# A change to a kernel

A Trainium2 kernel in raw Bass. Each change is traced through the code before it is run; then its result is given, and at the end why.

## The inputs

From the reference program:

~~~python
kernel_name = 'mk_adaln_d1_jaxref_r8_5e7944'
~~~

The reference program's inputs, by name, type and shape:

~~~text
L0_attn_x: float32 [16, 512, 128]
L0_attn_w_qkv: float32 [3072, 128]
L0_attn_w_out: float32 [128, 1024]
L0_ffn_Wqkv: float32 [384, 128]
L0_ffn_bqkv: float32 [384]
L0_ffn_Wo: float32 [128, 128]
L0_ffn_bo: float32 [128]
L0_ffn_g1: float32 [128]
L0_ffn_be1: float32 [128]
L0_ffn_g2: float32 [128]
L0_ffn_be2: float32 [128]
L0_ffn_Wg: float32 [8, 128]
L0_ffn_W1: float32 [8, 128, 512]
L0_ffn_b1: float32 [8, 512]
L0_ffn_W2: float32 [8, 512, 128]
L0_ffn_b2: float32 [8, 128]
L0_c: float32 [16, 128]
L0_wmod: float32 [128, 768]
~~~

## The kernel

This version passes the check below. Parts that the changes do not touch are left out, as marked.

~~~python
from contextlib import ExitStack
import concourse.bass as bass
from concourse import mybir
F32 = mybir.dt.float32
F32R = mybir.dt.float32r
BF = mybir.dt.bfloat16
I32 = mybir.dt.int32
U32 = mybir.dt.uint32
ALU = mybir.AluOpType
ACT = mybir.ActivationFunctionType
AX = mybir.AxisListType
P = 128
NB, T, C = 16, 512, 128
NH, G = 16, 8
NI = NB * G
NT = NB * T // P
NE, DF = 8, 512
NS = NT + NE
RW = 3 * C + 1
IX, XC, GC = C, C + 1, 2 * C + 1
STR = NB * T + P
OOB = 1 << 20
EPS = 1e-5
WK, NW = 96, T // 64
def program(nc, a, out, debug=None):
    x_d = a["x"].rearrange("(n p) c -> p n c", p=P)
    x1_d = nc.dram_tensor("x1_scratch", [T, NB, C], F32).ap()
    md_d = nc.dram_tensor("mod_scratch", [2, NB, 3 * C], F32).ap()
    xs_d = nc.dram_tensor("sorted_scratch", [NE * STR + NE * P, RW], F32).ap()
    top = ExitStack()
    with top:
        def sbt(ctx, name, shape, dt=F32):
            return ctx.enter_context(nc.sbuf_tensor(name, shape, dt))
        def sem(name):
            return top.enter_context(nc.semaphore(name))
        banks = [top.enter_context(nc.psum_tensor(f"bank{i}", [P, 512], F32)) for i in range(8)]
        ident = sbt(top, "ident", [P, P])
        identb = sbt(top, "identb", [P, P], BF)
        b1t = sbt(top, "b1t", [P, NE * 4])
        modp = sbt(top, "modp", [P, 3 * C])
        bc = sbt(top, "bc", [P, 6, C])
        wfa = sbt(top, "wfa", [P, 4 * C + NE + 3])
        con = sbt(top, "con", [P, 8 * NE + NS])
        rows = sbt(top, "rows", [P, NT], I32)
        trf = sbt(top, "trf", [P, 2 * P])
        bkf = sbt(top, "bkf", [P, P])
        s_l2 = sem("s_l2")
        s_pre = sem("a_pre")
        p1 = ExitStack()
        mod = sbt(p1, "mod", [P, NB, 3 * C])
        cos = sbt(p1, "cos", [P, T])
        sin = sbt(p1, "sin", [P, T])
# ... lines 53 to 57 left out
        zrow = sbt(p1, "zrow", [P, RW])
        xt = [sbt(p1, f"xt{n}", [P, 4, C]) for n in range(4)]
        hh = sbt(p1, "hh", [P, 4, C])
        xn = sbt(p1, "xn", [P, 4, C])
# ... lines 62 to 91 left out
        otl = [sbt(p1, f"otl{n}", [P, T], F32R) for n in range(2)]
        yt = sbt(p1, "yt", [P, T])
        x1 = [sbt(p1, f"x1{n}", [P, 4, C]) for n in range(2)]
        s_x = [sem(f"a_x{n}") for n in range(4)]
        s_ct = sem("a_ct")
# ... lines 97 to 125 left out
        s_xl = sem("a_xl")
        s_pj = sem("a_pj")
        s_rope = sem("a_rope")
        s_sw = [sem("a_sw0"), sem("a_sw1")]
        s_add = sem("a_add")
        s_sc = sem("a_sc")
        s_mx = sem("a_mx")
        s_exp = sem("a_exp")
        s_ri = sem("a_ri")
        s_nm = sem("a_nm")
        s_tr = sem("a_tr")
        s_te = sem("a_te")
        s_ve = sem("a_ve")
        s_vd = [sem(f"a_vd{n}") for n in range(4)]
        s_pv = sem("a_pv")
        s_ot = sem("a_ot")
        s_op = sem("a_op")
        s_y = sem("a_y")
        s_woh = sem("a_woh")
        s_wol = sem("a_wol")
        s_ol = sem("a_ol")
        s_yt = sem("a_yt")
        s_x1 = sem("a_xo")
        s_x1d = [sem("a_x1d0"), sem("a_x1d1")]
        PJ, SC, TR, OB, ACC = banks[0:2], banks[2:4], banks[4:6], banks[6], banks[7]
        LS, LE, LT, LV, LO, LY = 2, 3, 4, 5, 6, 9
        SLOTS = NI + LY
        plan = [("xn", 0)]
        for s in range(SLOTS):
            if s < NI:
                plan += [("rope", s, 0), ("rope", s, 1)]
            if s >= LY and (s - LY) % G == G - 1:
                plan.append(("yt", (s - LY) // G))
            if s < NI:
                if s % G == 6 and s // G + 1 < NB:
                    plan.append(("xn", s // G + 1))
                plan.append(("v", s))
        pj_use = {w: n for n, w in enumerate(plan)}
        def vd_count(n):
            return (32 if n % 4 == 3 else 48) * (n // 4 + 1)
        with nc.Block() as blk:
            @blk.sync
            def _(sp):
                def x_in(b):
                    sp.dma_start(xt[b % 4][:, :, :], x_d[:, 4 * b:4 * b + 4, :]).then_inc(s_x[b % 4], 16)
                x_in(0)
                sp.dma_start(ct[:, :], a["ct"]).then_inc(s_ct, 16)
                for n in range(2):
                    c = slice(384 * n, 384 * n + 384)
                    sp.dma_start(wmod[:, c], a["wmod"][:, c]).then_inc(s_wm[n], 16)
                    if n == 0:
                        sp.dma_start(ident[:, :], a["ident"]).then_inc(s_id, 16)
                for n in range(3):
                    c = slice(1024 * n, 1024 * n + 1024)
                    sp.dma_start(wf3[:, c], a["wqkv"][:, c]).then_inc(s_wf[n], 16)
                sp.dma_start(cos[:, :], a["cos"]).then_inc(s_cs, 16)
                sp.dma_start(sin[:, :], a["sin"]).then_inc(s_cs, 16)
                sp.dma_start(mf[:, :], a["masks"]).then_inc(s_mf, 16)
                for n in range(2):
                    sp.dma_start(x1[n][:, :, :], a["wo"][:, 4 * n:4 * n + 4, :]).then_inc(s_wo, 16)
                sp.dma_start(b1t[:, :], a["b1"]).then_inc(s_b1, 16)
                for b in range(1, 4):
                    x_in(b)
# ... lines 189 to 192 left out
                for b in range(2):
                    sp.dma_start(mod[:, b, :], md_d[0, b:b + 1, :].to_broadcast([P, 3 * C])).then_inc(s_md, 16)
                for s in range(SLOTS):
                    if s < NI:
                        sp.wait_ge(s_rope, 2 * s + 2)
                        if s >= 2:
                            sp.wait_ge(s_add, s - 1)
                        for k in range(4):
                            d, m = slice(32 * k, 32 * k + 32), slice(32 * (k ^ 1), 32 * (k ^ 1) + 32)
                            sp.dma_start(sw[s % 2][d, :, :], mm[s % 2][m, 1, :, :]).then_inc(s_sw[s % 2], 16)
                        half, j = divmod(s, 4)
                        v = vw[half % 2]
                        if half >= 2:
                            sp.wait_ge(s_pv, 4 * (half - 2) + 4)
                        else:
                            sp.wait_ge(s_zi, 1)
                            sp.wait_ge(s_wlo, 3)
                            sp.wait_ge(s_mk, 3)
                        sp.wait_ge(s_ve, s + 1)
                        sp.dma_start(v[32:96, 2 * j, :], vn[j][0:64, :]).then_inc(s_vd[j], 16)
                        sp.dma_start(v[0:96, 2 * j + 1, :], vn[j][32:128, :]).then_inc(s_vd[j], 16)
                        if j < 3:
                            sp.dma_start(v[0:32, 2 * j + 2, :], vn[j][96:128, :]).then_inc(s_vd[j], 16)
                    if s == NI - 8:
                        for dst, src in ((bc[:, :, :].rearrange("p a b -> p (a b)"), "bc"), (wfa, "fw"), (con, "con"),
                                         (rows, "rows"), (trf, "tri")):
                            sp.dma_start(dst[:, :], a[src]).then_inc(s_l2, 16)
                        sp.dma_start(bkf[:, :], a["blk"][:, 0:P]).then_inc(s_l2, 16)
                    if s == 0:
                        sp.wait_ge(s_gt, 14)
                        sp.dma_start(md_d[1], ms[:, 1, :]).then_inc(s_mp, 16)
                    if s % G == 3 and s // G + 2 < NB:
                        b = s // G + 2
                        sp.dma_start(mod[:, b, :], md_d[0, b:b + 1, :].to_broadcast([P, 3 * C])).then_inc(s_md, 16)
                    if s == NI - 7:
                        sp.wait_ge(s_mp, 32)
                        for r in range(P // NB):
                            sp.dma_start(modp[r * NB:(r + 1) * NB, :], md_d[1]).then_inc(s_mp, 16)
                    if s < NE:
                        sp.dma_start(xs_d[NE * STR + s * P:NE * STR + (s + 1) * P, :], zrow[:, :]).then_inc(s_pre, 16)
                    if s >= LY and (s - LY) % G == G - 1:
                        b = (s - LY) // G
                        sp.wait_ge(s_x1, b + 1)
                        sp.dma_start(x1_d.rearrange("(j p) b c -> b p j c", p=P)[b], x1[b % 2][:, :, :])\
                          .then_inc(s_x1d[b % 2], 16)
                        if b + 4 < NB:
                            x_in(b + 4)
                sp.wait_ge(s_x1d[0], 16 * (NB // 2))
                sp.wait_ge(s_x1d[1], 16 * (NB // 2))
                sp.wait_ge(s_pre, 16 * NE)
                sp.wait_ge(s_b1, 16)
                sp.wait_ge(s_mp, 32 + 16 * (P // NB))
            @blk.tensor
            def _(pe):
                def bank_of(w):
                    n = pj_use[w]
                    if n >= 2:
                        v = plan[n - 2]
                        if v[0] == "rope":
                            pe.wait_ge(s_rope, 2 * v[1] + v[2] + 1)
                        elif v[0] == "v":
                            pe.wait_ge(s_ve, v[1] + 1)
                        elif v[0] == "yt":
                            pe.wait_ge(s_y, v[1] + 1)
                        else:
                            pe.wait_ge(s_xl, v[1] + 1)
                    return PJ[n % 2]
                def to_columns(b):
                    dst = bank_of(("xn", b))
                    pe.wait_ge(s_xn, b + 1)
                    if b == 0:
                        pe.wait_ge(s_xr, 1)
                    for j in range(4):
                        ins = pe.transpose(dst[:, j * P:(j + 1) * P], xn[:, j, :], ident[:, :])
                    ins.then_inc(s_pj, 1)
                def values(n):
                    b, h, j = n // 8, n // 4 % 2, n % 4
                    o = 2048 + 512 * h
                    dst = bank_of(("v", n))
                    x0, x1_ = (t[b % 2][:, j * P:(j + 1) * P] for t in (xh, xl))
                    if n % 8 == 0:
                        pe.wait_ge(s_wlo, 3)
                        pe.wait_ge(s_xl, b + 1)
                    pe.matmul(dst[:, :], x0, wh[:, o:o + 512], start=True, stop=False)
                    pe.matmul(dst[:, :], x0, wl[:, o:o + 512], start=False, stop=False)
                    pe.matmul(dst[:, :], x1_, wh[:, o:o + 512], start=False, stop=True).then_inc(s_pj, 1)
                pe.wait_ge(s_si, 3)
                for n in range(2):
# ... lines 281 to 284 left out
                pe.wait_ge(s_gt, 2)
                pe.matmul(banks[4][:, 0:2 * C], ident[0:NB, 0:1].to_broadcast([NB, P]), ms[:, 0, 0:2 * C], start=True, stop=True)\
                    .then_inc(s_mb, 1)
                to_columns(0)
                for s in range(SLOTS):
                    if s < NI:
                        b, g = divmod(s, G)
                        if g == 0:
                            pe.wait_ge(s_xl, b + 1)
                        for j in range(2):
                            dst = bank_of(("rope", s, j))
                            o = j * NH * 64 + g * P
                            if s == 0:
                                pe.wait_ge(s_wlo, j + 1)
                            pe.matmul(dst[:, :], wh[:, o:o + P], xh[b % 2][:, :], start=True, stop=False)
                            pe.matmul(dst[:, :], wh[:, o:o + P], xl[b % 2][:, :], start=False, stop=False)
                            pe.matmul(dst[:, :], wl[:, o:o + P], xh[b % 2][:, :], start=False, stop=True).then_inc(s_pj, 1)
                    i = s - LO
                    if 0 <= i < NI:
                        b, g = divmod(i, G)
                        pe.wait_ge(s_ot, i + 1)
                        if i == 0:
                            pe.wait_ge(s_woh, 2)
                            pe.wait_ge(s_wol, 2)
                        if g == 0 and b:
                            pe.wait_ge(s_yt, b)
                        pe.matmul(ACC[:, :], woh[:, g, :], oth[i % 2][:, :], start=(g == 0), stop=False, skip_group_check=True)
                        pe.matmul(ACC[:, :], wol[:, g, :], oth[i % 2][:, :], start=False, stop=False, skip_group_check=True)
                        pe.wait_ge(s_ol, i + 1)
                        pe.matmul(ACC[:, :], woh[:, g, :], otl[i % 2][:, :], start=False, stop=(g == G - 1),
                                  skip_group_check=True).then_inc(s_op, 1)
                    i = s - LS
                    if 0 <= i < NI:
                        if i:
                            pe.wait_ge(s_mx, 2 * i)
                        pe.wait_ge(s_add, i + 1)
                        t = qk[i % 2]
                        for p in range(4):
                            for e in range(2):
                                w = 2 * p + e
                                for h in range(2):
                                    r = slice(64 * h, 64 * h + 64)
                                    ins = pe.matmul(SC[h][64 * e:64 * e + 64, p * WK:(p + 1) * WK],
                                                    t[r, 0, 32 + 64 * w:96 + 64 * w], t[r, 1, 64 * w:64 * w + WK],
                                                    start=True, stop=True, skip_group_check=True)
                        ins.then_inc(s_sc, 1)
                    i = s - LY
                    if 0 <= i < NI and i % G == G - 1:
                        b = i // G
                        dst = bank_of(("yt", b))
                        pe.wait_ge(s_yt, b + 1)
                        for j in range(4):
                            ins = pe.transpose(dst[:, j * P:(j + 1) * P], yt[:, j * P:(j + 1) * P], ident[:, :])
                        ins.then_inc(s_pj, 1)
                    if s < NI and s % G == 6 and s // G + 1 < NB:
                        to_columns(s // G + 1)
                    i = s - LV
                    if 0 <= i < NI:
                        half = i // 4
                        if i % 4 == 0:
                            for j in range(4):
                                pe.wait_ge(s_vd[j], vd_count(4 * half + j))
                        if i:
                            pe.wait_ge(s_ot, i)
                            pe.wait_ge(s_ol, i)
                        pe.wait_ge(s_te, 2 * i + 2)
                        for w in range(NW):
                            for h in range(2):
                                c = 128 * (i % 4) + 64 * h
                                ins = pe.matmul(OB[64 * h:64 * h + 64, 64 * w:64 * w + 64],
                                                vw[half % 2][:, w, c:c + 64], pT[i % 2][:, h, 64 * w:64 * w + 64],
                                                start=True, stop=True, skip_group_check=True)
                        ins.then_inc(s_pv, 1)
                    if s < NI:
                        values(s)
                    i = s - LT
                    if 0 <= i < NI:
                        pe.wait_ge(s_nm, i + 1)
                        if i == 0:
                            pe.wait_ge(s_hm, 2)
                        for h in range(2):
                            if i:
                                pe.wait_ge(s_te, 2 * i - 1 + h)
                            for p in range(4):
                                ins = pe.transpose(TR[h][0:WK, p * P:(p + 1) * P], pr[i % 2][:, h, p, :], ident[:, :])
                            ins.then_inc(s_tr, 1)
            @blk.vector
            def _(dve):
                n = [0]
                def link(ins):
                    n[0] += 1
                    ins.then_inc(s_dv, 1)
                    dve.wait_ge(s_dv, n[0])
                def layer_stats(b):
                    x = xt[b % 4]
                    dve.wait_ge(s_x[b % 4], 16 * (b // 4 + 1))
                    for j in range(4):
                        dve.bn_stats(st[:, j, :], x[:, j, :]).then_inc(s_st, 1)
                    dve.wait_ge(s_st, 8 * b + 4)
                    if b:
                        dve.wait_ge(s_hc, b)
                    for j in range(4):
                        dve.bn_aggr(mv[:, j, :], st[:, j, :]).then_inc(s_st, 1)
                def centre(b):
                    dve.wait_ge(s_ln, 2 * b + 2)
                    if b:
                        dve.wait_ge(s_xn, b)
                    for j in range(4):
                        ins = dve.tensor_scalar(hh[:, j, :], xt[b % 4][:, j, :], mv[:, j, 0:1], lnr[:, j:j + 1],
                                                ALU.subtract, ALU.mult)
                    ins.then_inc(s_hc, 1)
                def x_low(b):
                    dve.wait_ge(s_xh, b + 1)
                    dve.tensor_tensor(xl[b % 2][:, :], PJ[pj_use[("xn", b)] % 2][:, :], xh[b % 2][:, :].bitcast(F32),
                                      ALU.subtract).then_inc(s_xl, 1)
                layer_stats(0)
# ... lines 401 to 422 left out
                def w_low(k):
                    c = slice(1024 * k, 1024 * k + 1024)
                    dve.wait_ge(s_whi, k + 1)
                    if k == 0:
                        dve.scalar_tensor_tensor(out=wl[:, c], in0=wf3[:, c], scalar=-0.125, in1=wh[:, c].bitcast(F32),
                                                 op0=ALU.mult, op1=ALU.subtract).then_inc(s_wlo, 1)
                    else:
                        dve.tensor_tensor(wl[:, c], wf3[:, c], wh[:, c].bitcast(F32), ALU.subtract).then_inc(s_wlo, 1)
                centre(0)
                gates(0)
                dve.wait_ge(s_mb, 1)
                dve.wait_ge(s_hc, 1)
                dve.tensor_tensor(hh[:, :, :], hh[:, :, :], banks[4][:, C:2 * C].unsqueeze(1).to_broadcast([P, 4, C]), ALU.mult)\
                    .then_inc(s_hm, 1)
                dve.wait_ge(s_hm, 1)
                dve.tensor_tensor(hh[:, :, :], hh[:, :, :], banks[4][:, 0:C].unsqueeze(1).to_broadcast([P, 4, C]), ALU.add)\
                    .then_inc(s_hm, 1)
                dve.wait_ge(s_hm, 2)
# ... lines 441 to 454 left out
                dve.tensor_scalar(msk[0:64, 1, :], mf[0:64, 320:320 + WK], -1.0, None, ALU.mult).then_inc(s_mk, 1)
                dve.tensor_scalar(msk[64:128, :, :], mf[64:128, 384:384 + WK].unsqueeze(1).to_broadcast([64, 2, WK]),
                                  -1.0, None, ALU.mult).then_inc(s_mk, 1)
                dve.tensor_copy(identb[:, :], ident[:, :]).then_inc(s_mk, 1)
                layer_stats(1)
                for s in range(SLOTS):
                    for j in range(2):
                        if s < NI:
                            u = pj_use[("rope", s, j)]
                            dve.wait_ge(s_pj, u + 1)
                            if s == 0:
                                dve.wait_ge(s_cs, 32)
                            if s >= 2 and j == 0:
                                dve.wait_ge(s_add, s - 1)
                                dve.wait_ge(s_sw[s % 2], 64 * (s // 2))
                            dve.tensor_tensor(mm[s % 2][:, 0, j, :], PJ[u % 2][:, :], cos[:, :], ALU.mult)
                            dve.tensor_tensor(mm[s % 2][:, 1, j, :], PJ[u % 2][:, :], sin[:, :], ALU.mult)\
                                .then_inc(s_rope, 1)
                    i = s - LS
                    if 0 <= i < NI:
                        dve.wait_ge(s_sc, i + 1)
                        if i == 0:
                            dve.wait_ge(s_mk, 3)
                        if i >= 2:
                            dve.wait_ge(s_exp, 2 * i - 2)
                        for h in range(2):
                            for p in range(4):
                                ins = dve.tensor_tensor_reduce(ms_[i % 2][:, h, p, :], SC[h][:, p * WK:(p + 1) * WK],
                                                               msk[:, min(p, 1), :], 1.0, 3.0e38, ALU.add, ALU.min,
                                                               mn[i % 2][:, h, p:p + 1])
                            ins.then_inc(s_mx, 1)
                    if s % G == 6 and s // G + 1 < NB:
                        x_low(s // G + 1)
                    i = s - LO
                    if 0 <= i < NI and i % G == G - 1:
                        b = i // G
                        dve.wait_ge(s_op, i + 1)
                        if b:
                            dve.wait_ge(s_pj, pj_use[("yt", b - 1)] + 1)
                        dve.tensor_copy(yt[:, :], ACC[:, :]).then_inc(s_yt, 1)
                    i = s - LY
                    if 0 <= i < NI and i % G == G - 1:
                        b = i // G
                        u = pj_use[("yt", b)]
                        dve.wait_ge(s_pj, u + 1)
                        if b >= 2:
                            dve.wait_ge(s_x1d[b % 2], 16 * (b // 2))
                        dve.tensor_tensor(x1[b % 2][:, :, :], PJ[u % 2][:, :].rearrange("p (j c) -> p j c", j=4),
                                          mod[:, b:b + 1, 2 * C:].to_broadcast([P, 4, C]), ALU.mult).then_inc(s_y, 1)
                    i = s - LE
                    if 0 <= i < NI:
                        dve.wait_ge(s_exp, 2 * i + 2)
                        if i >= 2:
                            dve.wait_ge(s_nm, i - 1)
                        dve.reciprocal(ri[i % 2][:, :], sums[i % 2][:, :]).then_inc(s_ri, 1)
                    i = s - LV
                    if 0 <= i < NI:
                        dve.wait_ge(s_ot, i + 1)
                        if i >= 2:
                            dve.wait_ge(s_op, i - 1)
                        dve.tensor_tensor(otl[i % 2][:, :], OB[:, :], oth[i % 2][:, :].bitcast(F32), ALU.subtract)\
                            .then_inc(s_ol, 1)
                    if s in (2, 3):
                        m = s - 2
                        dve.wait_ge(s_woh, m + 1)
                        dve.tensor_tensor(wol[:, 4 * m:4 * m + 4, :], x1[m][:, :, :],
                                          woh[:, 4 * m:4 * m + 4, :].bitcast(F32), ALU.subtract).then_inc(s_wol, 1)
                    b, r = s // G + 1, s % G
                    if b < NB:
                        if r == 1:
                            centre(b)
                    if r == 7 and b + 1 < NB:
                        layer_stats(b + 1)
            @blk.gpsimd
            def _(pool):
# ... lines 530 to 532 left out
                def shape(b):
                    md = mod[:, b:b + 1, :]
                    pool.wait_ge(s_st, 8 * b + 8)
                    if b:
# ... lines 537 to 542 left out
                    pool.wait_ge(s_hc, b + 1)
                    pool.tensor_tensor(hh[:, :, :], hh[:, :, :], md[:, :, C:2 * C].to_broadcast([P, 4, C]), ALU.mult)\
                        .then_inc(s_hm, 1)
                    yield
                    pool.wait_ge(s_hm, 2 * b + 1)
                    pool.tensor_tensor(hh[:, :, :], hh[:, :, :], md[:, :, 0:C].to_broadcast([P, 4, C]), ALU.add)\
                        .then_inc(s_hm, 1)
                    yield
                def scale(b):
                    pool.wait_ge(s_sq, 4 * b + 4)
                    if b:
                        pool.wait_ge(s_xn, b)
                    pool.tensor_scalar(rms[:, :], ssq[:, :], 1.0 / C, 1e-6, ALU.mult, ALU.add).then_inc(s_rm, 1)
                    pool.wait_ge(s_rm, 2 * b + 1)
                    pool.tensor_tensor(rms[:, :], rms[:, :], nhalf[:, :], ALU.pow).then_inc(s_rm, 1)
# ... lines 558 to 569 left out
                sh = iter(())
                for s in range(SLOTS):
                    i = s - 1
                    if 0 <= i < NI:
                        pool.wait_ge(s_sw[i % 2], 64 * (i // 2 + 1))
                        if i >= 2:
                            pool.wait_ge(s_sc, i - 1)
                        pool.tensor_tensor(qk[i % 2][:, :, 32:], mm[i % 2][:, 0, :, :], sw[i % 2][:, :, :], ALU.add)\
                            .then_inc(s_add, 1)
                    i = s - LE
                    if 0 <= i < NI:
                        pool.wait_ge(s_ri, i + 1)
                        t = pr[i % 2][:, :, :, :].rearrange("p h w k -> p (h w) k")
                        pool.tensor_tensor(t, t, ri[i % 2][:, :].unsqueeze(2).to_broadcast([P, 8, WK]), ALU.mult)\
                            .then_inc(s_nm, 1)
                    b, r = s // G + 1, s % G
                    if b < NB:
                        if r == 0:
                            sh = shape(b)
                        if r < 3:
                            next(sh)
                        if r == 4:
                            scale(b)
                    i = s - LY
                    if 0 <= i < NI and i % G == G - 1:
                        b = i // G
                        pool.wait_ge(s_y, b + 1)
                        pool.tensor_tensor(x1[b % 2][:, :, :], x1[b % 2][:, :, :], xt[b % 4][:, :, :], ALU.add)\
                            .then_inc(s_x1, 1)
            @blk.scalar
            def _(act):
                def squares(b):
                    act.wait_ge(s_hm, 2 * b + 2)
                    if b:
                        act.wait_ge(s_rm, 2 * b - 1)
                    for j in range(4):
                        if b or j:
                            act.wait_ge(s_sq, 4 * b + j)
                        act.activation(sq[:, :], hh[:, j, :], ACT.Square, accum_out=ssq[:, j:j + 1]).then_inc(s_sq, 1)
                def scaled(b):
                    act.wait_ge(s_rm, 2 * b + 2)
                    if b:
                        act.wait_ge(s_pj, pj_use[("xn", b - 1)] + 1)
                    for j in range(4 if b else 2):
                        ins = act.activation(xn[:, j, :], hh[:, j, :], ACT.Copy, scale=rms[:, j:j + 1])
                    ins.then_inc(s_xn, 1)
                def x_high(b):
                    u = pj_use[("xn", b)]
                    act.wait_ge(s_pj, u + 1)
                    if b >= 2:
                        act.wait_ge(s_pj, pj_use[("rope", 8 * (b - 2) + 7, 1)] + 1)
                    act.activation(xh[b % 2][:, :], PJ[u % 2][:, :], ACT.Copy).then_inc(s_xh, 1)
                act.wait_ge(s_ct, 16)
                act.activation(ctw[:, 0, :], ct[:, :], ACT.Exp, scale=-1.0).then_inc(s_e, 1)
                for n in range(3):
                    c = slice(1024 * n, 1024 * n + 1024)
                    act.wait_ge(s_wf[n], 16)
                    act.activation(wh[:, c], wf3[:, c], ACT.Copy, scale=(-0.125, 1.0, 1.0)[n]).then_inc(s_whi, 1)
                scaled(0)
                x_high(0)
                for s in range(SLOTS):
                    i = s - LV
                    if 0 <= i < NI:
                        if i >= 2:
                            act.wait_ge(s_pv, i - 1)
# ... lines 635 to 637 left out
                    i = s - LE
                    if 0 <= i < NI:
                        for h in range(2):
                            act.wait_ge(s_mx, 2 * i + h + 1)
                            if i >= 2 and h == 0:
                                act.wait_ge(s_tr, 2 * (i - 2) + 2)
                                act.wait_ge(s_ri, i - 1)
# ... lines 645 to 648 left out
                            ins.then_inc(s_exp, 1)
                    if s % G == 6 and s // G + 1 < NB:
                        x_high(s // G + 1)
                    i = s - LV
                    if 0 <= i < NI:
                        act.wait_ge(s_pv, i + 1)
                        if i >= 2:
                            act.wait_ge(s_op, i - 1)
                        act.activation(oth[i % 2][:, :], OB[:, :], ACT.Copy).then_inc(s_ot, 1)
                    if s in (1, 2):
                        m = s - 1
                        act.wait_ge(s_wo, 32)
                        act.activation(woh[:, 4 * m:4 * m + 4, :], x1[m][:, :, :], ACT.Copy).then_inc(s_woh, 1)
                    b, r = s // G + 1, s % G
                    if s < NI:
                        u = pj_use[("v", s)]
                        act.wait_ge(s_pj, u + 1)
                        if s >= 4:
                            act.wait_ge(s_vd[s % 4], vd_count(s - 4))
                        else:
                            act.wait_ge(s_wlo, 3)
                        act.activation(vn[s % 4][:, :], PJ[u % 2][:, :], ACT.Copy).then_inc(s_ve, 1)
                    if b < NB:
                        if r == 3:
                            squares(b)
                        if r == 5:
                            scaled(b)
        p1.close()
        if debug == 1:
            return
        phase2(nc, a, out, top, sbt, sem, banks, x1_d, xs_d,
               (ident, identb, b1t, modp, bc, wfa, con, rows, trf, bkf, s_l2), debug)
def phase2(nc, a, out, top, sbt, sem, banks, x1_d, xs_d, keep, debug):
    ident, identb, b1t, modp, bc, wfa, con, rows, trf, bkf, s_l2 = keep
    NQ = NT // 4
    NR = 11
    rr = sbt(top, "rr", [P, 4 * NR, RW])
    w8 = con[:, 0:4 * NE].rearrange("p (j e) -> p j e", e=NE)
    ebase = con[:, 4 * NE:8 * NE].rearrange("p (j e) -> p j e", e=NE)
    steps = con[:, 8 * NE:]
    carry = sbt(top, "carry", [P, NE])
    slot = sbt(top, "slot", [P, NT], I32)
    w2 = sbt(top, "w2", [P, NE, 4, C])
    gcol = sbt(top, "gcol", [P, 3])
    s_sca = [sem(f"s_sca{n}") for n in range(4)]
    p2 = ExitStack()
    wf, wfo, wg, fb = wfa[:, 0:3 * C], wfa[:, 3 * C:4 * C], wfa[:, 4 * C:4 * C + NE], wfa[:, 4 * C + NE:]
    gg = sbt(p2, "gg", [P, 2, C])
    blk_m = sbt(p2, "blkm", [P, 4, 32], BF)
    trb = sbt(p2, "trb", [P, 2 * P], BF)
    nhalf = sbt(p2, "fnh", [P, 8])
    hc = [sbt(p2, f"hc{n}", [P, 4, C]) for n in range(2)]
    h2 = [sbt(p2, f"h2{n}", [P, 4, C]) for n in range(7)]
    hT = [sbt(p2, f"hT{n}", [P, 4 * P]) for n in range(2)]
    qT = [sbt(p2, f"fq{n}", [P, 4 * P]) for n in range(2)]
    kT = [sbt(p2, f"fk{n}", [P, 4 * P]) for n in range(2)]
    va = [sbt(p2, f"fv{n}", [P, 4, C]) for n in range(3)]
    mx = sbt(p2, "fmx", [P, 16])
# ... lines 707 to 764 left out
    X, RING = banks[0:4], banks[4:8]
    FIRST, LAST = -3, NQ + 6
    order = []
    for s in range(FIRST, LAST):
        order += [w for w in (("t1", s), ("q", s), ("k", s), ("rk", s - 6), ("pt", s - 2), ("v", s), ("t3", s - 5),
                              ("lg", s - 5), ("wo", s - 3)) if 0 <= w[1] < NQ]
    r_use = {w: n for n, w in enumerate(order)}
    emptied = {"t1": s_he, "q": s_qe, "k": s_ke, "pt": s_pe, "v": s_ve, "t3": s_ye, "lg": s_le, "wo": s_u, "rk": s_rkd}
    def ring(*w):
        return RING[r_use[w] % 4]
    def quad(v):
        return 0 <= v < NQ
    def norms(s):
        return 4 * len([v for v in range(FIRST, s + 1) if quad(v + 2) or quad(v - 4)])
# ... lines 779 to 789 left out
    NG = 8
# ... lines 791 to 801 left out
    NX, NF = NR, 4
# ... lines 803 to 823 left out
    s_hx = sem("s_hx")
    s_m2 = sem("s_m2")
    s_b2b = sem("s_b2b")
    s_ux = sem("s_ux")
    s_zx = sem("s_zx")
    s_fin = [sem(f"s_fin{n}") for n in range(NF)]
    TY, HB, MB = banks[0:2], banks[2:4], banks[4:8]
    NQX = NS // 4
    def expert_words(eng):
        return nc.values_load_multi_w_load_instructions(pki[0:1, :], [eng], min_val=0, max_val=NE ** NG - 1)[1]
    def expert(words, t):
        return (words[t // NG] >> (3 * (t % NG))) & (NE - 1)
    def quad_rows(u):
        k = 4 * (u % NR)
        return rr[:, k:k + 4, :]
    with nc.Block() as blk:
        @blk.sync
        def _(sp):
            for u in range(NQ):
                if u >= 3:
                    sp.wait_ge(s_b1, 8 * (u - 2))
                if u >= NR:
                    sp.wait_ge(s_sca[(u - NR) % 4], 64 * ((u - NR) // 4 + 1))
                    sp.wait_ge(s_cn, u - NR + 1)
                src = x1_d[32 * u:32 * u + 32].rearrange("(k t) b c -> (t b) k c", k=4)
                sp.dma_start(quad_rows(u)[:, :, XC:XC + C], src).then_inc(s_xq[u % 3], 16)
                if 3 <= u < NR + 3:
                    sp.wait_ge(s_po, 5)
                    sp.dma_start(quad_rows(u - 3)[:, :, GC:GC + C], gg[:, 0:1, :].to_broadcast([P, 4, C])).then_inc(s_fl[(u - 3) % 2], 16)
                if u == 3:
                    for e in range(2):
                        sp.dma_start(w1s[e][:, :], a["W1"][:, e * DF:(e + 1) * DF]).then_inc(s_ws[e], 16)
                if u == 6:
                    sp.dma_start(w2[:, :, :, :], a["W2"]).then_inc(s_l3, 16)
                    sp.dma_start(b2r[:, :], a["b2"]).then_inc(s_l3, 16)
            sp.wait_ge(s_pz, 2)
            sp.wait_ge(s_pad, 1)
            for e in range(NE // 2):
                row = sp.value_load(padi[0:1, e:e + 1], min_val=0, max_val=NE * STR - P)
                sp.dma_start(xs_d[bass.ds(row, P), :], pad[:, :]).then_inc(s_pd, 16)
            sp.wait_ge(s_pd, 16 * NE)
            for n in range(4):
                sp.wait_ge(s_sca[n], 16 * NT // 4)
            sp.wait_ge(s_te, 1)
            for q in range(NQX):
                if q >= NX:
                    sp.wait_ge(s_fin[(q - NX) % NF], 64 * ((q - NX) // NF + 1))
                for k in range(4):
                    row = sp.value_load(offi[0:1, 4 * q + k:4 * q + k + 1], min_val=0, max_val=NE * (STR + P) - P)
                    sp.dma_start(xs[q % NX][:, k, :], xs_d[bass.ds(row, P), :]).then_inc(s_xs[q % NX], 16)
        @blk.gpsimd
        def _(pool):
# ... lines 876 to 883 left out
            pool.memset(pad[:, IX:IX + 1].bitcast(I32), OOB).then_inc(s_pz, 1)
            pool.wait_ge(s_l2, 16 * 6)
            for n in range(2):
                pool.tensor_tensor(gg[:, n, :], modp[:, 2 * C:], bc[:, 2 + n, :], ALU.mult).then_inc(s_po, 1)
            pool.wait_ge(s_po, 5)
            n = 0
            for s in range(FIRST, LAST):
# ... lines 891 to 908 left out
                if quad(u):
                    x = quad_rows(u)[:, :, XC:XC + C]
                    pool.wait_ge(s_cn, u + 1)
                    pool.tensor_tensor(x, x, gg[:, 1:2, :].to_broadcast([P, 4, C]), ALU.add).then_inc(s_c0, 1)
                u = s - 1
                if quad(u):
                    pool.wait_ge(s_ri, u + 1)
                    t = pp[u % 2][:, :, :].rearrange("p h (j k) -> p (h j) k", j=4)
                    pool.tensor_tensor(t, t, ri[u % 2][:, :].unsqueeze(2).to_broadcast([P, 16, 32]), ALU.mult)\
                        .then_inc(s_nm, 1)
                u = s - 6
# ... lines 920 to 931 left out
            def scatter(w, k):
                pool.indirect_dma_start(out=out[:, :], out_offset=bass.IndirectOffsetOnAxis(
                    ap=xs[w % NX][:, k, IX:IX + 1].bitcast(U32), axis=0), in_=ox[w % 3][:, k, :], in_offset=None,
                    bounds_check=NB * T - 1, oob_is_err=False).then_inc(s_fin[w % NF], 16)
# ... lines 936 to 954 left out
        def _(pe):
            def bank(*w):
                n = r_use[w]
                if n >= 4:
                    kind, v = order[n - 4]
                    pe.wait_ge(emptied[kind], v + 1)
                return RING[n % 4]
            pe.wait_ge(s_l2, 16 * 6)
            pe.transpose(X[0][:, 0:P], bc[:, 0, :], ident[:, :])
            pe.transpose(X[0][:, P:2 * P], bc[:, 1, :], ident[:, :])
            pe.transpose(X[0][:, 2 * P:3 * P], bc[:, 4, :], ident[:, :]).then_inc(s_eo, 1)
            pe.wait_ge(s_do, 7)
            pe.wait_ge(s_ao, 1)
            for s in range(FIRST, LAST):
                u = s
                if quad(u):
                    pe.wait_ge(s_h2, 2 * u + 2)
                    dst = bank("t1", u)
                    for j in range(4):
                        ins = pe.transpose(dst[:, j * P:(j + 1) * P], h2[u % 7][:, j, :], ident[:, :])
                    ins.then_inc(s_r, 1)
                u = s - 1
# ... lines 977 to 1063 left out
            def turn(r):
                q, k = divmod(r, 2)
                pe.wait_ge(s_xs[q % NX], 64 * (q // NX + 1))
                if r >= 2:
                    pe.wait_ge(s_yl, r - 1)
                for h in range(2):
                    ins = pe.transpose(TY[r % 2][:, h * P:(h + 1) * P], xs[q % NX][:, 2 * k + h, 0:C], ident[:, :])
                ins.then_inc(s_ty, 1)
            def up(t, e):
                r, h = divmod(t, 2)
                pe.wait_ge(s_yl, r + 1)
                if t >= 2:
                    pe.wait_ge(s_hx, t - 1)
                y0, y1 = (y[r % 2][:, h * P:(h + 1) * P] for y in (yh, yl))
                for c in range(4):
                    o = HB[t % 2][:, c * P:(c + 1) * P]
                    pe.matmul(o, w1h[:, bass.ds(e * DF + c * P, P)], y0, start=True, stop=False)
                    pe.matmul(o, w1h[:, bass.ds(e * DF + c * P, P)], y1, start=False, stop=False)
                    ins = pe.matmul(o, w1l[:, bass.ds(e * DF + c * P, P)], y0, start=False, stop=True)
                ins.then_inc(s_hm, 1)
            def down(t, e):
                q, k = divmod(t, 4)
                pe.wait_ge(s_hx, t + 1)
                if t >= 4:
                    pe.wait_ge(s_b2b, t - 3)
                for c in range(4):
                    ins = pe.matmul(MB[k][:, 0:C], hx[t % 3][:, c, :],
                                    w2f[:, bass.ds(e * DF + c * C, C)], start=(c == 0), stop=(c == 3))
                ins.then_inc(s_m2, 1)
# ... lines 1093 to 1199 left out
            def high(r):
                act.wait_ge(s_ty, r + 1)
                if r >= 2:
                    act.wait_ge(s_hm, 2 * (r - 1))
                act.activation(yh[r % 2][:, :], TY[r % 2][:, 0:2 * P], ACT.Copy).then_inc(s_yh, 1)
# ... lines 1205 to 1219 left out
        def _(dve):
            def stats(src, k, u, m, done):
                if u:
                    dve.wait_ge(done, 8 * u)
                for j in range(4):
                    dve.bn_stats(st[k][:, j, :], src[:, j, :]).then_inc(done, 1)
                dve.wait_ge(done, 8 * u + 4)
                for j in range(4):
                    dve.bn_aggr(m[:, k, j, :], st[k][:, j, :]).then_inc(done, 1)
            def prepare():
                dve.wait_ge(s_l2, 16 * 6)
                dve.tensor_tensor(modp[:, 0:C], modp[:, 0:C], bc[:, 4, :], ALU.add).then_inc(s_do, 1)
                for g in range(4):
                    r = slice(32 * g, 32 * g + 32)
                    dve.tensor_copy(blk_m[r, :, :], bkf[r, r].unsqueeze(1).to_broadcast([32, 4, 32])).then_inc(s_do, 1)
                dve.tensor_copy(trb[:, :], trf[:, :]).then_inc(s_do, 1)
                dve.tensor_copy(carry[:, :], ebase[:, 0, :]).then_inc(s_do, 1)
            dve.wait_ge(s_po, 3)
            for s in range(FIRST, LAST):
# ... lines 1239 to 1267 left out
                if quad(u):
# ... lines 1269 to 1276 left out
                    dve.wait_ge(s_do, 1)
                    dve.tensor_tensor(v, v, modp[:, 0:C].unsqueeze(1).to_broadcast([P, 4, C]), ALU.add).then_inc(s_h2, 1)
                u = s - 1
                if quad(u):
# ... lines 1281 to 1339 left out
                if s == 9:
                    dve.wait_ge(s_l3, 32)
                    b2e = b2r[:, :].rearrange("p (e c) -> p e c", e=NE)
                    dve.tensor_tensor(b2e, b2e, bc[:, 1:2, :].to_broadcast([P, NE, C]), ALU.add).then_inc(s_b2a, 1)
            n = [0]
            def link(ins):
                n[0] += 1
                ins.then_inc(s_rt, 1)
                dve.wait_ge(s_rt, n[0])
# ... lines 1349 to 1373 left out
            def low(r):
                dve.wait_ge(s_yh, r + 1)
                if r >= 2:
                    dve.wait_ge(s_hm, 2 * (r - 1))
                dve.tensor_tensor(yl[r % 2][:, :], TY[r % 2][:, 0:2 * P], yh[r % 2][:, :], ALU.subtract)\
                    .then_inc(s_yl, 1)
# ... lines 1380 to 1434 left out
def _tables():
# ... lines 1436 to 1450 left out
    blk = np.tile(blk, (1, 4)).astype(np.float32)
    tri = (np.arange(P)[:, None] < np.arange(P)[None, :]).astype(np.float32)
    con = np.concatenate([np.tile(8.0 - np.arange(NE, dtype=np.float32), (P, 4)),
                          np.tile(float(STR) * np.arange(NE, dtype=np.float32), (P, 4)),
                          128.0 * np.arange(NS)[None, :] + np.arange(P)[:, None]], 1)
    p, n = np.arange(P)[:, None], np.arange(NT)[None, :]
    rows = ((p % NB) * T + 8 * n + p // NB).astype(np.int32)
# ... lines 1458 to 1477 left out
def kernel(**inputs):
# ... lines 1479 to 1485 left out
    args = {k: nc.dram_tensor(f"in_{k}", v.shape, _mybir.dt.from_np(v.dtype), kind="ExternalInput").ap()
            for k, v in data.items()}
    out = nc.dram_tensor("out_0", (NB * T, C), _mybir.dt.float32, kind="ExternalOutput").ap()
# ... lines 1489 to 1492 left out
~~~

## The check

Each version is built for the chip and then run in the instruction-level simulator with its race detector on. The run must end, and the outputs must be finite and agree with the reference within bounds. A version can fail by a data race, a semaphore race, a deadlock, NaN or inf, wrong values, a read of memory that it has not written, or a refusal by the build. The simulator fills memory that was never written with NaN and refuses most reads of bytes that still belong to an earlier tile.

## Change 1, to the kernel above

~~~diff
--- before.py
+++ after.py
@@ -147,6 +147,7 @@
         s_yt = sem("a_yt")
         s_x1 = sem("a_xo")
         s_x1d = [sem("a_x1d0"), sem("a_x1d1")]
+        s_xe = sem("a_xe")
         PJ, SC, TR, OB, ACC = banks[0:2], banks[2:4], banks[4:6], banks[6], banks[7]
         LS, LE, LT, LV, LO, LY = 2, 3, 4, 5, 6, 9
         SLOTS = NI + LY
@@ -232,9 +233,14 @@
                         sp.dma_start(xs_d[NE * STR + s * P:NE * STR + (s + 1) * P, :], zrow[:, :]).then_inc(s_pre, 16)
                     if s >= LY and (s - LY) % G == G - 1:
                         b = (s - LY) // G
+                        dst = x1_d.rearrange("(j p) b c -> b p j c", p=P)[b]
                         sp.wait_ge(s_x1, b + 1)
-                        sp.dma_start(x1_d.rearrange("(j p) b c -> b p j c", p=P)[b], x1[b % 2][:, :, :])\
-                          .then_inc(s_x1d[b % 2], 16)
+                        if b + 1 < NB:
+                            sp.dma_start(dst, x1[b % 2][:, :, :]).then_inc(s_x1d[b % 2], 16)
+                        else:
+                            sp.dma_start(dst[:, 0:1, :], x1[b % 2][:, 0:1, :]).then_inc(s_x1d[b % 2], 16)
+                            sp.wait_ge(s_x1, b + 2)
+                            sp.dma_start(dst[:, 1:, :], x1[b % 2][:, 1:, :]).then_inc(s_xe, 16)
                         if b + 4 < NB:
                             x_in(b + 4)
                 sp.wait_ge(s_x1d[0], 16 * (NB // 2))
@@ -334,6 +340,10 @@
                         dst = bank_of(("yt", b))
                         pe.wait_ge(s_yt, b + 1)
                         for j in range(4):
+                            if b + 1 == NB and j == 1:
+                                ins.then_inc(s_pj, 1)
+                                pe.wait_ge(s_yt, b + 2)
+                                dst = PJ[(pj_use[("yt", b)] + 1) % 2]
                             ins = pe.transpose(dst[:, j * P:(j + 1) * P], yt[:, j * P:(j + 1) * P], ident[:, :])
                         ins.then_inc(s_pj, 1)
                     if s < NI and s % G == 6 and s // G + 1 < NB:
@@ -491,7 +501,11 @@
                         dve.wait_ge(s_op, i + 1)
                         if b:
                             dve.wait_ge(s_pj, pj_use[("yt", b - 1)] + 1)
-                        dve.tensor_copy(yt[:, :], ACC[:, :]).then_inc(s_yt, 1)
+                        if b + 1 < NB:
+                            dve.tensor_copy(yt[:, :], ACC[:, :]).then_inc(s_yt, 1)
+                        else:
+                            dve.tensor_copy(yt[:, 0:P], ACC[:, 0:P]).then_inc(s_yt, 1)
+                            dve.tensor_copy(yt[:, P:], ACC[:, P:]).then_inc(s_yt, 1)
                     i = s - LY
                     if 0 <= i < NI and i % G == G - 1:
                         b = i // G
@@ -499,8 +513,18 @@
                         dve.wait_ge(s_pj, u + 1)
                         if b >= 2:
                             dve.wait_ge(s_x1d[b % 2], 16 * (b // 2))
-                        dve.tensor_tensor(x1[b % 2][:, :, :], PJ[u % 2][:, :].rearrange("p (j c) -> p j c", j=4),
-                                          mod[:, b:b + 1, 2 * C:].to_broadcast([P, 4, C]), ALU.mult).then_inc(s_y, 1)
+                        if b + 1 < NB:
+                            dve.tensor_tensor(x1[b % 2][:, :, :], PJ[u % 2][:, :].rearrange("p (j c) -> p j c", j=4),
+                                              mod[:, b:b + 1, 2 * C:].to_broadcast([P, 4, C]), ALU.mult).then_inc(s_y, 1)
+                        else:
+                            for n, j in enumerate((slice(0, 1), slice(1, 4))):
+                                dve.wait_ge(s_pj, u + 1 + n)
+                                dve.tensor_tensor(x1[b % 2][:, j, :], PJ[(u + n) % 2][:, :].rearrange("p (j c) -> p j c", j=4)[:, j, :],
+                                                  mod[:, b:b + 1, 2 * C:].to_broadcast([P, j.stop - j.start, C]),
+                                                  ALU.mult).then_inc(s_y, 1)
+                                dve.wait_ge(s_y, b + 1 + n)
+                                dve.tensor_tensor(x1[b % 2][:, j, :], x1[b % 2][:, j, :], xt[b % 4][:, j, :], ALU.add)\
+                                    .then_inc(s_x1, 1)
                     i = s - LE
                     if 0 <= i < NI:
                         dve.wait_ge(s_exp, 2 * i + 2)
@@ -591,7 +615,7 @@
                         if r == 4:
                             scale(b)
                     i = s - LY
-                    if 0 <= i < NI and i % G == G - 1:
+                    if 0 <= i < NI and i % G == G - 1 and i + 1 < NI:
                         b = i // G
                         pool.wait_ge(s_y, b + 1)
                         pool.tensor_tensor(x1[b % 2][:, :, :], x1[b % 2][:, :, :], xt[b % 4][:, :, :], ALU.add)\
@@ -677,9 +701,9 @@
         if debug == 1:
             return
         phase2(nc, a, out, top, sbt, sem, banks, x1_d, xs_d,
-               (ident, identb, b1t, modp, bc, wfa, con, rows, trf, bkf, s_l2), debug)
+               (ident, identb, b1t, modp, bc, wfa, con, rows, trf, bkf, s_l2, s_xe), debug)
 def phase2(nc, a, out, top, sbt, sem, banks, x1_d, xs_d, keep, debug):
-    ident, identb, b1t, modp, bc, wfa, con, rows, trf, bkf, s_l2 = keep
+    ident, identb, b1t, modp, bc, wfa, con, rows, trf, bkf, s_l2, s_xe = keep
     NQ = NT // 4
     NR = 11
     rr = sbt(top, "rr", [P, 4 * NR, RW])
@@ -845,6 +869,8 @@
                 if u >= NR:
                     sp.wait_ge(s_sca[(u - NR) % 4], 64 * ((u - NR) // 4 + 1))
                     sp.wait_ge(s_cn, u - NR + 1)
+                if u == 4:
+                    sp.wait_ge(s_xe, 16)
                 src = x1_d[32 * u:32 * u + 32].rearrange("(k t) b c -> (t b) k c", k=4)
                 sp.dma_start(quad_rows(u)[:, :, XC:XC + C], src).then_inc(s_xq[u % 3], 16)
                 if 3 <= u < NR + 3:
~~~

### Trace

1. Hunks, in order.
- A semaphore `s_xe` is added.
- SP: for b = 15 the store to `x1_d` is split into column group 0 (`s_x1d[1]`) and groups 1 to 3 (`s_xe`), behind `s_x1` 16 and 17.
- PE: for the last `yt`, transpose 0 goes to the `bank_of` bank and transposes 1 to 3 go to the other PJ bank. There are two `s_pj` increments.
- DVE, slot 133: the copy ACC to `yt` becomes two pieces, each raising `s_yt`.
- DVE, slot 136: multiply and residual add per piece, on `x1[1]`, `xt[3]`, `mod`, `s_y`, `s_x1`.
- Pool: the add for b = 15 is dropped.
- `keep` carries `s_xe`, and phase 2 SP waits for it at u = 4.

2. Numbers. NB = 16, NI = 128, LY = 9, SLOTS = 137. The `yt` copy for b = 15 has i = 127, so s = 133. The transposes and final DVE work are at s = 136. The tail of `plan` is rope(127,0), rope(127,1), v 127, yt 14 (slot 128), yt 15 (slot 136). With u the index of yt 15, u-1 is yt 14 and u-2 is v 127.

3. `yt` and `s_yt`. Fourteen trips beyond the first are unchanged, so `s_yt` is 15 before slot 133. The two pieces make 16 and 17. PE waits for `b + 1` = 16 before reading `yt[:, 0:P]` and for `b + 2` = 17 before reading the rest. The second copy writes only `yt[:, P:]` while transpose 0 reads the first 128 columns. The overwrite of yt 14's data is held by `dve.wait_ge(s_pj, pj_use[("yt", b - 1)] + 1)`, which stands before both pieces. PE's ACC guard `pe.wait_ge(s_yt, b)` never asks for more than 15. ACC has no later matmul in phase 1.

4. PE's second bank. Is `PJ[(u + 1) % 2]` free? Its last user is yt 14 (index u-1), read by the DVE multiply of slot 128. `bank_of` waits only for u-2, `s_ve` 128. The new wait is `s_yt` 17, raised by a DVE instruction of slot 133, later on the same engine than that multiply. The Trainium skill page on TensorE describes the VectorE queue as strict FIFO. Besides, DVE itself passes `s_op` 128 in between. The kernel's rope pair, where only the second product raises `s_rope`, uses the same reading of an increment. The bank is released before the wait passes.

5. PE increments. At j = 1 `ins` is still transpose 0, so `ins.then_inc(s_pj, 1)` gives u+1. After transpose 3, the last increment gives u+2. DVE waits for u+1 (n = 0) and u+2 (n = 1), reading `PJ[u % 2]` slice 0 and then `PJ[(u + 1) % 2]` slices 1 to 3. The transposes use `dst[:, j * P:...]` with unchanged j, so the places agree. No other plan entry follows, so the extra increment shifts no later count.

6. Bank collision. The early DVE read is in `PJ[u % 2]` while PE writes the other bank. The PSUM page of the Trainium skill forbids sharing a bank × quadrant, and two different banks run clean. In slot 133 ACC is read after `s_op` 128, the last matmul into it.

7. DVE piece work. `x1[1]` is free once `s_x1d[1]` reaches 16 * 7 = 112, the store of b = 13. Each multiply raises `s_y` to 16 or 17, and `dve.wait_ge(s_y, b + 1 + n)` precedes the add, so the same-engine read after write is guarded. Pool's waits on `s_y` stop at 15. `xt[3]` for b = 15 landed before `layer_stats(15)`, on this same engine, and no later load reuses it, since `b + 4 < NB` fails. Shapes are [P,1,C] and [P,3,C] on all operands; each instruction has at most one PSUM input.

8. `s_x1` now has two producers: Pool for 1 to 15, DVE for 16 and 17. Could DVE's increment arrive before Pool's fifteenth and meet the wait for 15? Pool's b = 14 add is at slot 128. Pool then does the `s_nm` products of slots 129 and 130. PE waits for `s_nm` 128 before the transposes of head 127. Those lead through `s_tr`, `s_te`, `s_pv`, `s_ot`, `s_op` to DVE's slot 133 wait for `s_op` 128. Is Pool's earlier add complete by then? The GPSIMD page says consecutive Pool instructions are no barrier between cores. Yet completion needs all eight, each core working in order, so the completed later product has the add behind it on every core. The increments are ordered.

9. SP stores. Piece 0 follows `s_x1` 16, brings `s_x1d[1]` to 128, and the final wait for `16 * (NB // 2)` covers it. Piece 1 follows 17 and raises `s_xe` to 16. DVE's final work waits for nothing SP does after these waits, so no cycle arises.

10. Phase 2 DRAM reads. In `x1_d`, row t = 128 j + p, so piece 1 covers t from 128 to 511. Quad u reads t from 32u to 32u + 31: quads 0 to 3 end at 127, and quad 4 starts at 128. `sp.wait_ge(s_xe, 16)` stands before the load of quad 4, and later quads follow on SP. Batches below 15 are covered by the block's final waits.

11. SBUF after `p1.close()`. The last store may still read `x1[1][:, 1:, :]` when phase 2 begins, and nothing at the end of phase 1 waits for `s_xe`. Does a phase 2 tensor written early lie on those bytes? `x1` stands after mod (24576 bytes), wide weights, `vw` and the others, thus high in the stack. `rr`, at 44 * 385 * 4 = 67760 bytes, starts low, right after the kept tensors. `w2`, gated by u = 6 on SP, follows in the low part. Expert buffers written after the `s_sca` waits are behind SP's u = 4 wait. Which p2 tensor, if any, covers the high bytes is decided by left-out lines, so the printed lines show no overlap with an early write. This remains the one open place.

12. Resources and the dropped add. One semaphore more; the total cannot be formed but growth is one. The Pool block removed for b = 15 carried the wait for `s_y` 16, the add and its `s_x1` increment, and DVE now does that work. `keep` is packed and unpacked with twelve names in the same order.

13. Forecast. Counts, banks, increments and DRAM rows agree. The riskiest new access is the in-flight read and DRAM write of the last store across the block boundary; for DRAM it is closed by `sp.wait_ge(s_xe, 16)` at u = 4, and for SBUF it depends on unseen placement. A data race there is the only candidate, so a pass is the more likely result.

Verdict before the run: it passes the check (chance of passing: 71 in 100).

### Result

The version passed the check.

## Why change 1 passed

A near version failed with a data race:

~~~text
PsumBankConflict: PSUM bank conflict (core 0): PE WRITE(bank1) and the earlier DVE READ(bank1) both use PSUM bank 1, partitions 0-31, and nothing orders them: the earlier instruction is DVE instruction #3095 and engine PE is only synchronized with DVE instructions through #3094.
Prior Instruction I-13788 : DVE TensorTensor wait:S[a_pj]>=416 out=[dt.float32@x11_set:[[512, 128], [1, 128]]] in=[dt.float32@bank1_set:[[512, 128], [1, 128]], dt.float32@mod_set+6016:[[6144, 128], [1, 128]]] op=AluOpType.mult  update:S[a_y]++1
[cut]
~~~

From that version to this one:

~~~diff
--- before.py
+++ after.py
@@ -344,4 +344,5 @@
                                 ins.then_inc(s_pj, 1)
                                 pe.wait_ge(s_yt, b + 2)
+                                dst = PJ[(pj_use[("yt", b)] + 1) % 2]
                             ins = pe.transpose(dst[:, j * P:(j + 1) * P], yt[:, j * P:(j + 1) * P], ident[:, :])
                         ins.then_inc(s_pj, 1)
@@ -519,5 +520,5 @@
                             for n, j in enumerate((slice(0, 1), slice(1, 4))):
                                 dve.wait_ge(s_pj, u + 1 + n)
-                                dve.tensor_tensor(x1[b % 2][:, j, :], PJ[u % 2][:, :].rearrange("p (j c) -> p j c", j=4)[:, j, :],
+                                dve.tensor_tensor(x1[b % 2][:, j, :], PJ[(u + n) % 2][:, :].rearrange("p (j c) -> p j c", j=4)[:, j, :],
                                                   mod[:, b:b + 1, 2 * C:].to_broadcast([P, j.stop - j.start, C]),
                                                   ALU.mult).then_inc(s_y, 1)
~~~

The risk lies in splitting the last `yt` transpose so that PE and DVE overlap. The plan has 416 entries, so `pj_use[("yt", 15)]` is 415. PE's transpose 0 goes to `PJ[1]`, and its increment lets DVE pass `s_pj` 416 and read that bank while PE is still to write columns 128 to 511.

In the near version those writes went to the same bank. Its message names that pair: the DVE multiply waiting for `S[a_pj]>=416` reads bank1 and PE writes bank1. PE is ordered only through DVE #3094, likely the second `yt` copy, and the multiply is #3095. Disjoint columns do not help. The checker's message and the Trainium skill's PSUM page both count bank and 32-partition quadrant.

Here `dst = PJ[(pj_use[("yt", b)] + 1) % 2]` sends transposes 1 to 3 to bank 0, and `PJ[(u + n) % 2]` reads them there. Bank 0 last held yt 14, entry 414. DVE read it in slot 128, before the slot 133 copy that raises `s_yt` to 17, for which PE waits.

The DRAM split also holds: quads 0 to 3 read rows up to 127, and `sp.wait_ge(s_xe, 16)` precedes quad 4.

On a chip. No chip run of this version is shown, and a pass in the simulator leaves that open.

The trace in hindsight. The forecast was right. Steps 4 to 6 decided it: the second bank is released through `s_yt` 17, the columns and banks agree on both engines, and the early read and the later writes use different banks. Step 8 closes the shared `s_x1` through `s_nm` 128 and `s_op` 128, and step 10 has the row split right.

Step 11's placement of `x1` behind "wide weights, `vw`" rests on left-out declarations. Its doubt about a phase 2 tensor over the last store's source is settled for the checker by the clean run. The printed lines do not show which tensors take those bytes.

To carry over. When a PSUM result is split so that one engine reads the first piece while TensorE writes the rest, check that the pieces lie in different banks or quadrants, and that the second bank's previous reader is ordered before the new write.
